# A change to a kernel

A Trainium2 kernel in raw Bass. Each change is traced through the code before it is run; then its result is given, and at the end why.

## The inputs

From the reference program:

~~~python
kernel_name = 'mk_adaln_d1_jaxref_r8_f899e5'
~~~

The reference program's inputs, by name, type and shape:

~~~text
L0_attn_x: float32 [8, 512, 128]
L0_attn_w_qkv: float32 [384, 128]
L0_attn_w_swiglu: float32 [256, 128]
L0_attn_w_out: float32 [128, 128]
L0_ffn_gate_w: float32 [16, 128]
L0_ffn_w1: float32 [16, 128, 512]
L0_ffn_w2: float32 [16, 512, 128]
L0_c: float32 [8, 128]
L0_wmod: float32 [128, 768]
~~~

## The kernel

This version passes the check below. Parts that the changes do not touch are left out, as marked.

~~~python
import concourse.bass as bass
from concourse import mybir
from contextlib import ExitStack
def adaln_attention_moe(
    nc: bass.Bass,
    x_d: bass.AP,
    w_qkv_d: bass.AP,
    w_swiglu_d: bass.AP,
    w_out_d: bass.AP,
    gate_w_d: bass.AP,
    w1_d: bass.AP,
    w2_d: bass.AP,
    c_d: bass.AP,
    wmod_d: bass.AP,
    out_d: bass.AP,
):
    f32 = mybir.dt.float32
    f32r = mybir.dt.float32r
    bf16 = mybir.dt.bfloat16
    i32 = mybir.dt.int32
    ALU = mybir.AluOpType
    ACT = mybir.ActivationFunctionType
    X = mybir.AxisListType.X
    P = 128
    NB, T, D = x_d.shape
    NJ = T // P
    NTOK = NB * T
    NE, _, FF = w1_d.shape
    NF = FF // P
    CAP = int(1.25 * NTOK / NE)
    CAP += CAP % 2
    NSLOT = NE * CAP
    NPAIR = NE // 2
    PS = 2 * CAP
    NS = PS // P
    EPS_RMS = 1.1920929e-07
    EPS_LN = 1e-05
    NOWHERE = 1 << 20
    C_X1, C_GB, C_TOK, C_PROB, ROW = D, 2 * D, 3 * D, 3 * D + 1, 3 * D + 2
    SA, CA, GA, SB, CB, GB = range(6)
    disp_d = nc.dram_tensor("dispatched_rows", [NSLOT, ROW], f32, kind="Internal").ap()
    ctx = ExitStack()
    with ctx:
        def sb(name, shape, dt=f32):
            return ctx.enter_context(nc.sbuf_tensor(name, shape, dt))
        def sem(name):
            return ctx.enter_context(nc.semaphore(name))
        bank01 = ctx.enter_context(nc.psum_tensor("bank01", [P, 1024], f32))
        bank67 = ctx.enter_context(nc.psum_tensor("bank67", [P, 1024], f32))
        bank2, bank3, bank4, bank5 = [
            ctx.enter_context(nc.psum_tensor(f"bank{n}", [P, 512], f32)) for n in (2, 3, 4, 5)]
        ps_qk = bank01[:, :].rearrange("p (j c) -> p j c", j=NJ)
        ps_t = bank2[:, :]
        ps_rank = bank2[:, 0:NJ * NE]
        ps_v = bank3[:, :].rearrange("p (j c) -> p j c", j=NJ)
        ps_mh = bank3[:, 0:NJ]
        ps_w = bank4[:, :]
        ps_logit = bank4[:, 0:NJ * NE]
        ps_kv = bank5[:, :]
        ps_u = bank67[:, 0:512]
        ps_g = bank67[:, 512:1024]
        ps_xt = bank01[:, 0:PS]
        ps_y = bank67[:, 0:PS]
        ps_h = [bank2, bank3, bank4]
        ps_o = [bank5[:, 0:CAP], bank67[:, PS:PS + CAP]]
        ident = sb("ident", [P, P])
        tri = sb("tri", [P, T])
        ones = sb("ones", [P, T])
        tri_b = sb("tri_b", [P, P], bf16)
        ones_b = sb("ones_b", [P, P], bf16)
        eps = sb("eps", [P, 4])
        rev_i = sb("rev_i", [P, NJ * NE], i32)
        rev = sb("rev", [P, NJ, NE])
        tokid = sb("tokid", [P, NTOK // P], i32)
        blank = sb("blank", [P, ROW])
# ... lines 76 to 100 left out
        NHT = 5
# ... lines 102 to 109 left out
        w1 = [sb(f"w1_{n}", [P, 2, FF]) for n in range(2)]
        w2 = [sb(f"w2_{n}", [P, 2, NF, D]) for n in range(2)]
        w1h, w1l = [[sb(f"{name}{n}", [P, 2, NF, P], f32r) for n in range(2)]
                    for name in ("w1h", "w1l")]
        RING = 4
        hin, rest, HT, xth, xtl = [], [], [], [], []
        with ExitStack() as routed:
            def expert_buffers(buffers, name, shape, n, dt=f32):
                for m in range(len(buffers), n):
                    buffers.append(routed.enter_context(nc.sbuf_tensor(f"{name}{m}", shape, dt)))
            expert_buffers(hin, "hin", [P, NS, D], RING)
            expert_buffers(rest, "rest", [P, NS, ROW - D], RING)
            expert_buffers(HT, "HT", [P, NF, CAP], 2)
            expert_buffers(xth, "xth", [P, PS], 2, f32r)
            expert_buffers(xtl, "xtl", [P, PS], 2, f32r)
            expert_buffers(w1, "w1_", [P, 2, FF], RING)
            expert_buffers(w2, "w2_", [P, 2, NF, D], RING)
            OT = routed.enter_context(nc.sbuf_tensor("OT", [P, PS], f32))
        ewkv = [sb(f"ewkv{n}", [P, NJ, 3, D]) for n in range(2)]
# ... lines 129 to 139 left out
        GT = [sb(f"GT{n}", [P, T]) for n in range(2)]
# ... lines 141 to 159 left out
        slot = sb("slot", [P, NB, NJ], i32)
        yw = junk[:, 0:NS, :]
        x_tiles = x_all[:, :, :, :].rearrange("p b j d -> p (b j) d")
        fin = [x_tiles[:, n * NS:(n + 1) * NS, :] for n in range(RING)]
        rows = sb("rows", [P, NB, NJ, ROW])
        x_in = [sem(f"x_in{n}") for n in range(NB)]
        c_in, wmod_in, w_in, blank_out = [sem(n) for n in ("c_in", "wmod_in", "w_in", "blank_out")]
        mod1_done = sem("mod1_done")
        ones_done = sem("ones_done")
        consts, c_step, mod_ps, mod_step, mod_done = [
            sem(n) for n in ("consts", "c_step", "mod_ps", "mod_step", "mod_done")]
        pool_setup = sem("pool_setup")
        wt_ps, wt_done, diag_done, row_ps, row_done = [
            sem(n) for n in ("wt_ps", "wt_done", "diag_done", "row_ps", "row_done")]
        (ln1_st, ln1_mv, ln1_ln, ln1_rs, xh_done, xhT_ps, hT_done, hsq_done, mh_ps,
         qk_ps, v_ps, ssq_done, nrm_a, nrm_b, nrl_done, nrr_done,
         ew_done, kv_done) = [sem(n) for n in (
             "ln1_st", "ln1_mv", "ln1_ln", "ln1_rs", "xh_done", "xhT_ps", "hT_done", "hsq_done",
             "mh_ps", "qk_ps", "v_ps", "ssq_done", "nrm_a",
             "nrm_b", "nrl_done", "nrr_done", "ew_done", "kv_done")]
        (eqT_ps, ekT_ps, kvT_ps, wsum_done, kvsum_done, den_done, lden_done, rden_done, yT_done, u_ps, g_ps,
         gc_done, eg_done, lg_done, sg_done, gs_done, GT_done) = [sem(n) for n in (
             "eqT_ps", "ekT_ps", "kvT_ps", "wsum_done", "kvsum_done", "den_done", "lden_done", "rden_done",
             "yT_done", "u_ps", "g_ps", "gc_done", "eg_done", "lg_done", "sg_done", "gs_done",
             "GT_done")]
        (x1_ps, x1_done, ln2_st, ln2_mv, ln2_ln, ln2_rs, nm2_done, xh2_done, xh2T_ps, h2T_done, h2_ps,
         h2_done, logit_ps, mx_done, dl_done, pe_done, psm_done, prob_done, cand_done, best_done,
         oh_done, seen_done, rank_ps, rk_done, rank_done, sl_done, slot_done,
         gb_in) = [sem(n) for n in (
             "x1_ps", "x1_done", "ln2_st", "ln2_mv", "ln2_ln", "ln2_rs", "nm2_done", "xh2_done", "xh2T_ps",
             "h2T_done", "h2_ps", "h2_done", "logit_ps", "mx_done", "dl_done", "pe_done",
             "psm_done", "prob_done", "cand_done", "best_done", "oh_done",
             "seen_done", "rank_ps", "rk_done", "rank_done", "sl_done", "slot_done", "gb_in")]
        pool_past = sem("pool_past")
        w1h_done, w1l_done, xth_done = sem("w1h_done"), sem("w1l_done"), sem("xth_done")
        x1_out, scattered = sem("x1_out"), sem("scattered")
        w1_in = [sem(f"w1_in{n}") for n in range(RING)]
        w2_in = [sem(f"w2_in{n}") for n in range(RING)]
        hin_in = [sem(f"hin_in{n}") for n in range(RING)]
        rest_in = [sem(f"rest_in{n}") for n in range(RING)]
        final_out = [sem(f"final_out{n}") for n in range(RING)]
        xt_ps, xt_done, h_ps, h_done, o_ps, o_done, y_ps, yw_done, fin_done = [
            sem(n) for n in ("xt_ps", "xt_done", "h_ps", "h_done", "o_ps", "o_done", "y_ps",
                             "yw_done", "fin_done")]
        def after(eng, s, b, lag=0):
            if isinstance(b, int) and b - lag < 0:
                return
            eng.wait_ge(s, b + 1 - lag)
        def carry_waits(eng, s):
            eng.sem_inc(s, 1)
        freed = {"w": (mod1_done, 1)}
        def claim(pe, bank, reader, b):
            if bank in freed:
                pe.wait_ge(*freed[bank])
            freed[bank] = (reader, b + 1)
        def weigh_sums(eng, b):
            after(eng, rden_done, b)
            after(eng, kvsum_done, b)
            after(eng, g_ps, b, 1)
            after(eng, u_ps, b, 1)
            eng.tensor_tensor(yT[:, :], kvsum[b % 2][:, :], rden[:, :], ALU.mult).then_inc(yT_done, 1)
        def silu(eng, b):
            after(eng, gc_done, b)
            after(eng, sg_done, b)
            after(eng, GT_done, b, 1)
            eng.tensor_tensor(gs[:, :], gc[:, :], sg[:, :], ALU.mult).then_inc(gs_done, 1)
        HEAD = CAP // P
        LAST_PARTS = ((NPAIR - 1, 0, HEAD), (NPAIR, HEAD, NS))
        LAST = NPAIR - 1
        block = ctx.enter_context(nc.Block())
        @block.sync
        def _(sp):
            sp.dma_start(c_sb[:, :], c_d).then_inc(c_in, 16)
            x_v = x_d.rearrange("b (j p) d -> p b j d", p=P)
            sp.dma_start(x_all[:, 0, :, :], x_v[:, 0, :, :]).then_inc(x_in[0], 16)
            sp.dma_start(wmod[:, :, :], wmod_d.rearrange("i (m d) -> i m d", m=6)
                         ).then_inc(wmod_in, 16)
            sp.dma_start(wqkv[:, :, :], w_qkv_d.rearrange("(m e) d -> e m d", m=3)).then_inc(w_in, 16)
            sp.dma_start(wsw[:, :, :], w_swiglu_d.rearrange("(m e) d -> e m d", m=2)).then_inc(w_in, 16)
            sp.dma_start(wout[:, :], w_out_d).then_inc(w_in, 16)
            sp.dma_start(gw[:, :], gate_w_d).then_inc(w_in, 16)
            for b in range(1, NB):
                sp.dma_start(x_all[:, b, :, :], x_v[:, b, :, :]).then_inc(x_in[b], 16)
            sp.wait_ge(pool_setup, 8)
            disp_v = disp_d.rearrange("(n p) c -> p n c", p=P)
            for q in range(NPAIR):
                sp.dma_start(disp_v[:, q * NS:(q + 1) * NS, :],
                             blank[:, :].unsqueeze(1).to_broadcast([P, NS, ROW])).then_inc(blank_out, 16)
            def load_w1(i):
                if i >= RING:
                    sp.wait_ge(w1l_done, i - RING + 1)
                sp.dma_start(w1[i % RING][:, :, :], w1_d[2 * i:2 * i + 2, :, :].rearrange("e d f -> d e f")
                             ).then_inc(w1_in[i % RING], 16)
            def load_w2(i):
                if i >= RING:
                    sp.wait_ge(o_ps, 2 * (i - RING) + 2)
                sp.dma_start(w2[i % RING][:, :, :, :].rearrange("p e f d -> p e (f d)"),
                             w2_d[2 * i:2 * i + 2, :, :].rearrange("e (p f) d -> p e (f d)", f=NF)
                             ).then_inc(w2_in[i % RING], 16)
            for i in range(2):
                load_w1(i)
                load_w2(i)
            sp.wait_ge(row_done, 4)
            for b in range(NB):
                sp.dma_start(rows[:, b, :, C_GB:C_GB + D],
                             gb_row[:, b, :].unsqueeze(1).to_broadcast([P, NJ, D])).then_inc(gb_in, 16)
            for b in range(NB):
                sp.wait_ge(x1_done, b + 1)
                sp.dma_start(out_d[b, :, :].rearrange("(j p) d -> p j d", p=P),
                             rows[:, b, :, C_X1:C_X1 + D]).then_inc(x1_out, 16)
            sp.wait_ge(scattered, 16 * NB * NJ)
            def slots_of(i):
                return disp_d[i * PS:(i + 1) * PS, :].rearrange("(n p) c -> p n c", p=P)
            def load_h2(i):
                if i >= RING:
                    sp.wait_ge(xt_ps, i - RING + 1)
                sp.dma_start(hin[i % RING][:, :, :], slots_of(i)[:, :, 0:D]).then_inc(hin_in[i % RING], 16)
            def load_rest(i):
                if i >= RING:
                    sp.wait_ge(final_out[i % RING], 16 * NS)
                sp.dma_start(rest[i % RING][:, :, :], slots_of(i)[:, :, D:ROW]).then_inc(rest_in[i % RING], 16)
            load_h2(0)
            load_h2(1)
            sp.wait_ge(x1_out, 16 * NB)
            for i in range(NPAIR):
                if i + 2 < NPAIR:
                    load_w1(i + 2)
                    load_w2(i + 2)
                load_rest(i)
                if i + 2 < NPAIR:
                    load_h2(i + 2)
            for n in range(RING):
                sp.wait_ge(final_out[n], 16 * NS * NPAIR // RING)
        @block.gpsimd
        def _(pool):
            pool.memset(ident[:, :], 0.0).then_inc(pool_setup, 1)
            pool.memset(tri[:, :], 1.0).then_inc(pool_setup, 1)
            pool.memset(blank[:, :], 0.0).then_inc(pool_setup, 1)
            pool.memset(ones_b[:, :], 1.0).then_inc(pool_setup, 1)
# ... lines 299 to 304 left out
            pool.memset(blank[:, C_TOK:C_TOK + 1].bitcast(i32), NOWHERE).then_inc(pool_setup, 1)
            pool.affine_select(out=ident[:, :], in_=ident[:, :], compare_op=ALU.not_equal, fill=1.0,
                               base=0, pattern=[[-1, P]], channel_multiplier=1).then_inc(consts, 1)
            pool.affine_select(out=tri[:, 0:P], in_=tri[:, 0:P], compare_op=ALU.is_ge, fill=0.0,
                               base=0, pattern=[[1, P]], channel_multiplier=-1).then_inc(consts, 1)
            pool.wait_ge(consts, 2)
            pool.tensor_copy(tri_b[:, :], tri[:, 0:P]).then_inc(consts, 1)
            rows_t = rows[:, :, :, :].rearrange("p b j c -> p (b j) c")
            pool.tensor_copy(rows_t[:, :, C_TOK].bitcast(i32), tokid[:, :])
            pool.tensor_copy(rev[:, :, :].rearrange("p j e -> p (j e)"), rev_i[:, :]).then_inc(consts, 1)
            pool.memset(ones[:, :], 1.0).then_inc(ones_done, 1)
            def squares(b):
                after(pool, hT_done, b)
                after(pool, mh_ps, b, 1)
                pool.tensor_tensor(hsq[:, :], hT[b % NHT][:, :], hT[b % NHT][:, :], ALU.mult
                                   ).then_inc(hsq_done, 1)
            def count_seen(b):
                after(pool, oh_done, b)
                after(pool, rank_ps, b)
                pool.tensor_tensor(seen[:, :, :], seen[:, :, :], oh[b % 2][:, :, :], ALU.add
                                   ).then_inc(seen_done, 1)
            def scatter(b):
                if b == 0:
                    pool.wait_ge(blank_out, 16 * NPAIR)
                    pool.wait_ge(gb_in, 16 * NB)
                after(pool, prob_done, b)
                after(pool, h2_done, b)
                after(pool, slot_done, b)
                for j in range(NJ):
                    pool.indirect_dma_start(
                        out=disp_d, out_offset=bass.IndirectOffsetOnAxis(ap=slot[:, b, j:j + 1], axis=0),
                        in_=rows[:, b, j, :], in_offset=None, bounds_check=NSLOT - 1,
                        oob_is_err=False).then_inc(scattered, 16)
            squares(0); squares(1); squares(2); silu(pool, 0); squares(3); weigh_sums(pool, 1)
            squares(4); weigh_sums(pool, 2); silu(pool, 1); squares(5); weigh_sums(pool, 3)
            count_seen(0); silu(pool, 3); weigh_sums(pool, 4); scatter(0); squares(6)
            weigh_sums(pool, 5); count_seen(1); squares(7); scatter(1); count_seen(2); scatter(2)
            weigh_sums(pool, 6); count_seen(3); weigh_sums(pool, 7); scatter(3); count_seen(4)
            scatter(4); count_seen(5); scatter(5); count_seen(6); scatter(6); scatter(7)
            pool.wait_ge(x1_out, 16 * NB)
            last_token = pool.to_reg(NTOK - 1)
            def send_tiles(part, i, n0, n1):
                after(pool, fin_done, part)
                carry_waits(pool, pool_past)
                for n in range(n0, n1):
                    pool.indirect_dma_start(
                        out=out_d.rearrange("b t d -> (b t) d"),
                        out_offset=bass.IndirectOffsetOnAxis(
                            ap=rest[i % RING][:, n, C_TOK - D:C_TOK - D + 1].bitcast(i32), axis=0),
                        in_=fin[i % RING][:, n, :], in_offset=None, bounds_check=last_token,
                        oob_is_err=False).then_inc(final_out[i % RING], 16)
            for i in range(LAST):
                send_tiles(i, i, 0, NS)
            for part, n0, n1 in LAST_PARTS:
                send_tiles(part, LAST, n0, n1)
        @block.scalar
        def _(act):
            act.preload_act_table_set("natural_log_exp_and_others")
            def ln1_scale(b):
                after(act, ln1_mv, b)
                act.activation(ln1[:, :], mv1[:, :, 1], ACT.Ln, bias=eps[:, 0:1]).then_inc(ln1_ln, 1)
                act.wait_ge(ln1_ln, b + 1)
                after(act, xh_done, b, 1)
                act.activation(rs1[:, :], ln1[:, :], ACT.Exp, scale=-0.5).then_inc(ln1_rs, 1)
            def modulate1(b):
                after(act, xhT_ps, b)
                after(act, x1_ps, b, NHT)
                if b == 0:
                    act.wait_ge(mod1_done, 1)
                act.activation(hT[b % NHT][:, :], ps_t, ACT.Identity, bias=mod[:, SA, b:b + 1],
                               scale=mod[:, CA, b:b + 1]).then_inc(hT_done, 1)
            def square_sums(b):
                after(act, qk_ps, b)
                after(act, nrm_b, b, 1)
                for j in range(NJ):
                    for m in range(2):
                        last = act.activation(junk[:, 2 * j + m, :], ps_qk[:, j, m * D:(m + 1) * D],
                                              ACT.Square, accum_out=ssq[:, j, m:m + 1])
                last.then_inc(ssq_done, 1)
            def rms_scales(b):
                after(act, nrm_b, b)
                act.activation(nrl[:, :], nrm[:, :], ACT.Ln).then_inc(nrl_done, 1)
                act.wait_ge(nrl_done, b + 1)
                after(act, kv_done, b, 1)
                act.activation(nrr[:, :], nrl[:, :], ACT.Exp, scale=-0.5).then_inc(nrr_done, 1)
# ... lines 390 to 400 left out
            def log_denominator(b):
                after(act, den_done, b)
                after(act, rden_done, b, 1)
                act.activation(lden[:, :], den[:, :], ACT.Ln).then_inc(lden_done, 1)
            def reciprocal(b):
                act.wait_ge(lden_done, b + 1)
                after(act, yT_done, b, 1)
                act.activation(rden[:, :], lden[:, :], ACT.Exp, scale=-1.0).then_inc(rden_done, 1)
            def exp_g(b):
                after(act, gc_done, b)
                after(act, lg_done, b, 1)
                act.activation(eg[:, :], gc[:, :], ACT.Exp, scale=-1.0).then_inc(eg_done, 1)
            def log_g(b):
                act.wait_ge(eg_done, b + 1)
                after(act, sg_done, b, 1)
                act.activation(lg[:, :], eg[:, :], ACT.Ln, bias=eps[:, 2:3]).then_inc(lg_done, 1)
            def sigmoid_g(b):
                act.wait_ge(lg_done, b + 1)
                after(act, gs_done, b, 1)
                act.activation(sg[:, :], lg[:, :], ACT.Exp, scale=-1.0).then_inc(sg_done, 1)
            def ln2_scale(b):
                after(act, ln2_mv, b)
                act.activation(ln2[:, :], mv2[:, :, 1], ACT.Ln, bias=eps[:, 0:1]).then_inc(ln2_ln, 1)
                act.wait_ge(ln2_ln, b + 1)
                after(act, nm2_done, b, 1)
                after(act, xh2_done, b, 1)
                act.activation(rs2[:, :], ln2[:, :], ACT.Exp, scale=-0.5).then_inc(ln2_rs, 1)
            def normalize2(b):
                after(act, nm2_done, b)
                after(act, xh2T_ps, b, 1)
                for j in range(NJ):
                    last = act.activation(xh2[:, j, :], rows[:, b, j, C_X1:C_X1 + D], ACT.Identity,
                                          bias=nm2[:, j:j + 1], scale=rs2[:, j:j + 1])
                last.then_inc(xh2_done, 1)
            def modulate2(b):
                if b == 0:
                    act.wait_ge(mod_done, 1)
                after(act, xh2T_ps, b)
                after(act, logit_ps, b, 1)
                after(act, h2_ps, b, 1)
                act.activation(h2T[:, :], ps_t, ACT.Identity, bias=mod[:, SB, b:b + 1],
                               scale=mod[:, CB, b:b + 1]).then_inc(h2T_done, 1)
            def h2_rows(b):
                after(act, h2_ps, b)
                act.copy(rows[:, b, :, 0:D], ps_g.rearrange("p (j d) -> p j d", d=D)).then_inc(h2_done, 1)
            def exp_logits(b):
                after(act, dl_done, b)
                after(act, psm_done, b, 1)
                act.activation(pe_[:, :, :], dl[:, :, :], ACT.Exp).then_inc(pe_done, 1)
            act.wait_ge(c_in, 16)
            act.activation(c_e[:, :], c_sb[:, :], ACT.Exp, scale=-1.0).then_inc(c_step, 1)
            def keep_weights():
                act.wait_ge(wt_ps, 1)
                act.mul(wqkvT[:, 0:D], bank01[:, 0:D], -1.0)
                act.copy(wqkvT[:, D:3 * D], bank01[:, D:3 * D])
                act.copy(wswT[:, :], bank01[:, 512:512 + 2 * D])
                act.copy(gwT[:, :], bank01[:, 512 + 2 * D:512 + 2 * D + NE]).then_inc(wt_done, 1)
            def keep_row(n):
                dst, src = ((woga, ps_w), (woga, ps_kv), (gb_row, ps_u), (gb_row, ps_t))[n]
                act.wait_ge(row_ps, n + 1)
                half = n % 2
                act.copy(dst[:, 4 * half:4 * half + 4, :], src.rearrange("p (b d) -> p b d", d=D)
                         ).then_inc(row_done, 1)
            ln1_scale(0); keep_weights(); modulate1(0); ln1_scale(1); square_sums(0); modulate1(1)
# ... lines 465 to 479 left out
            log_denominator(7); h2_rows(3); modulate2(4); exp_logits(3); reciprocal(7); normalize2(5)
            exp_g(6); log_g(6); h2_rows(4); exp_logits(4); sigmoid_g(6); modulate2(5); exp_g(7)
            log_g(7); sigmoid_g(7); exp_logits(5); h2_rows(5); ln2_scale(6); normalize2(6)
            modulate2(6); ln2_scale(7); h2_rows(6); exp_logits(6); normalize2(7); modulate2(7)
            h2_rows(7); exp_logits(7)
            HB = 3
            def w1_high(i):
                act.wait_ge(w1_in[i % RING], 16 * (i // RING + 1))
                if i >= 2:
                    act.wait_ge(h_ps, 2 * NF * (i - 1))
                act.copy(w1h[i % 2][:, :, :, :], w1[i % RING][:, :, :].rearrange("p e (m f) -> p e f m", f=NF)
                         ).then_inc(w1h_done, 1)
            def xt_high(i):
                after(act, xt_ps, i)
                if i >= 2:
                    act.wait_ge(h_ps, 2 * NF * (i - 1))
                act.copy(xth[i % 2][:, :], ps_xt).then_inc(xth_done, 1)
            act.preload_act_table_set("gelu_apprx_tanh_and_others")
            w1_high(0)
            w1_high(1)
            xt_high(0)
            def experts(i):
                for c in range(2 * NF):
                    e, f = c // NF, c % NF
                    if c == 2 * NF - 1 and i < LAST:
                        xt_high(i + 1)
                    act.wait_ge(h_ps, 2 * NF * i + c + 1)
                    if f == 0 and i >= 1:
                        act.wait_ge(o_ps, 2 * i - 1 + e)
                    act.activation(HT[e][:, f, :], ps_h[c % HB][:, 0:CAP], ACT.Gelu_apprx_tanh
                                   ).then_inc(h_done, 1)
                if i + 2 < NPAIR:
                    w1_high(i + 2)
# ... lines 513 to 515 left out
        def _(dve):
            def stats1(b):
                dve.wait_ge(x_in[b], 16)
                after(dve, ln1_mv, b, 1)
                for j in range(NJ):
                    last = dve.bn_stats(st1[:, j, :], x_all[:, b, j, :])
                last.then_inc(ln1_st, 1)
            def aggregate1(b):
                dve.wait_ge(ln1_st, b + 1)
                after(dve, ln1_ln, b, 1)
                after(dve, xh_done, b, 1)
                for j in range(NJ):
                    last = dve.bn_aggr(mv1[:, j, :], st1[:, j, :])
                last.then_inc(ln1_mv, 1)
            def normalize1(b):
                after(dve, ln1_rs, b)
                after(dve, xhT_ps, b, 1)
                for j in range(NJ):
                    last = dve.tensor_scalar(xh[:, j, :], x_all[:, b, j, :], mv1[:, j, 0:1],
                                             rs1[:, j:j + 1], ALU.subtract, ALU.mult)
                last.then_inc(xh_done, 1)
            def h_means(b):
                after(dve, mh_ps, b)
                after(dve, nrl_done, b, 1)
                after(dve, nrm_b, b, 1)
                dve.tensor_scalar(nrm[:, 2 * NJ:3 * NJ], ps_mh, 1.0 / D, EPS_RMS, ALU.mult, ALU.add)
                dve.tensor_scalar(mh[:, :], ps_mh, EPS_RMS / D, EPS_RMS * EPS_RMS, ALU.mult, ALU.add
                                  ).then_inc(nrm_a, 1)
            def qk_means(b):
                after(dve, ssq_done, b)
                dve.wait_ge(nrm_a, b + 1)
                dve.scalar_tensor_tensor(nrm[:, 0:2 * NJ].rearrange("p (j m) -> p j m", m=2), ssq[:, :, :],
                                         1.0 / D, mh[:, :].unsqueeze(2).to_broadcast([P, NJ, 2]),
                                         ALU.mult, ALU.add).then_inc(nrm_b, 1)
            def weigh_v(b):
                after(dve, v_ps, b)
                after(dve, ew_done, b)
                t = ewkv[b % 2]
                for j in range(NJ):
                    last = dve.scalar_tensor_tensor(t[:, j, 2, :], ps_v[:, j, :],
                                                    nrr[:, 2 * NJ + j:2 * NJ + j + 1],
                                                    t[:, j, 1, :], ALU.mult, ALU.mult)
                last.then_inc(kv_done, 1)
            def scan_w(b):
                if b == 0:
                    dve.wait_ge(ones_done, 1)
                after(dve, ekT_ps, b)
                after(dve, den_done, b, 1)
                dve.tensor_tensor_scan(wsum[:, :], ones[:, :], ps_w, 1e-06, ALU.mult, ALU.add
                                       ).then_inc(wsum_done, 1)
            def scan_kv(b):
                after(dve, kvT_ps, b)
                after(dve, yT_done, b, 2)
                dve.tensor_tensor_scan(kvsum[b % 2][:, :], ones[:, :], ps_kv, 0.0, ALU.mult, ALU.add
                                       ).then_inc(kvsum_done, 1)
            def denominator(b):
                after(dve, eqT_ps, b)
                dve.wait_ge(wsum_done, b + 1)
                after(dve, lden_done, b, 1)
                dve.scalar_tensor_tensor(den[:, :], ps_g, 1.0, wsum[:, :], ALU.add, ALU.mult
                                         ).then_inc(den_done, 1)
            def clamp_g(b):
                after(dve, g_ps, b)
                after(dve, gs_done, b, 1)
                dve.tensor_scalar(gc[:, :], ps_g, -43.0, None, ALU.max).then_inc(gc_done, 1)
            def gate_u(b):
                after(dve, gs_done, b)
                after(dve, u_ps, b)
                after(dve, x1_ps, b, 2)
                dve.tensor_tensor(GT[b % 2][:, :], gs[:, :], ps_u, ALU.mult).then_inc(GT_done, 1)
            def residual(b):
                after(dve, x1_ps, b)
                dve.tensor_tensor(rows[:, b, :, C_X1:C_X1 + D], x_all[:, b, :, :],
                                  ps_u.rearrange("p (j d) -> p j d", d=D), ALU.add).then_inc(x1_done, 1)
            def stats2(b):
                dve.wait_ge(x1_done, b + 1)
                after(dve, ln2_mv, b, 1)
                for j in range(NJ):
                    last = dve.bn_stats(st2[:, j, :], rows[:, b, j, C_X1:C_X1 + D])
                last.then_inc(ln2_st, 1)
            def aggregate2(b):
                dve.wait_ge(ln2_st, b + 1)
                after(dve, ln2_ln, b, 1)
                after(dve, nm2_done, b, 1)
                for j in range(NJ):
                    last = dve.bn_aggr(mv2[:, j, :], st2[:, j, :])
                last.then_inc(ln2_mv, 1)
            def shift2(b):
                after(dve, ln2_rs, b)
                after(dve, xh2_done, b, 1)
                dve.scalar_tensor_tensor(nm2[:, :], mv2[:, :, 0], -1.0, rs2[:, :], ALU.mult, ALU.mult
                                         ).then_inc(nm2_done, 1)
            def top_value(b):
                after(dve, logit_ps, b)
                lg_v = ps_logit.rearrange("p (j e) -> p j e", e=NE)
                dve.tensor_reduce(mx[:, :], lg_v, X, ALU.max).then_inc(mx_done, 1)
                dve.wait_ge(mx_done, b + 1)
                after(dve, pe_done, b, 1)
                after(dve, cand_done, b, 1)
                dve.tensor_tensor(dl[:, :, :], lg_v, mx[:, :].unsqueeze(2).to_broadcast([P, NJ, NE]),
                                  ALU.subtract).then_inc(dl_done, 1)
            def top_expert(b):
                dve.wait_ge(dl_done, b + 1)
# ... lines 619 to 628 left out
            def top_prob(b):
                after(dve, pe_done, b)
                dve.tensor_reduce(psm[:, :], pe_[:, :, :], X, ALU.add).then_inc(psm_done, 1)
                dve.wait_ge(psm_done, b + 1)
                dve.reciprocal(rows[:, b, :, C_PROB], psm[:, :]).then_inc(prob_done, 1)
            def slots(b):
# ... lines 635 to 645 left out
                dve.scalar_tensor_tensor(slot[:, b, :], sl_a[:, :], float(NE * CAP - 1), sl_o[:, :],
                                         ALU.add, ALU.add).then_inc(slot_done, 1)
            dve.memset(eps[:, 0:1], EPS_LN)
            dve.memset(eps[:, 1:2], 1e-06)
# ... lines 650 to 688 left out
            def diagonal(n):
                dst, m = ((diag_ga, GA), (diag_gb, GB))[n]
                dve.wait_ge(mod_done, 1)
                if n == 0:
                    dve.wait_ge(consts, 4)
                dve.tensor_tensor(dst[:, :, :], ident[:, :].unsqueeze(1).to_broadcast([P, NB, D]),
                                  mod[:, m, :].unsqueeze(2).to_broadcast([P, NB, D]), ALU.mult
                                  ).then_inc(diag_done, 1)
# ... lines 697 to 714 left out
            shift2(4); residual(5); scan_kv(6); stats2(5); aggregate2(5); scan_w(7); denominator(7)
            weigh_v(7); top_value(3); shift2(5); top_expert(3); scan_kv(7); top_prob(3); clamp_g(6)
            slots(3); top_value(4); top_expert(4); top_prob(4); silu(dve, 6); gate_u(6); clamp_g(7)
            slots(4); top_value(5); top_expert(5); residual(6); stats2(6); top_prob(5); aggregate2(6)
            silu(dve, 7); gate_u(7); shift2(6); slots(5); residual(7); stats2(7); aggregate2(7)
            top_value(6); shift2(7); top_expert(6); top_prob(6); slots(6); top_value(7); top_expert(7)
            top_prob(7); slots(7)
            def w1_low(i):
                after(dve, w1h_done, i)
                dve.tensor_tensor(w1l[i % 2][:, :, :, :],
                                  w1[i % RING][:, :, :].rearrange("p e (m f) -> p e f m", f=NF),
                                  w1h[i % 2][:, :, :, :].bitcast(f32), ALU.subtract).then_inc(w1l_done, 1)
            def xt_low(i):
                after(dve, xth_done, i)
                dve.tensor_tensor(xtl[i % 2][:, :], ps_xt, xth[i % 2][:, :].bitcast(f32), ALU.subtract
                                  ).then_inc(xt_done, 1)
            def combine(part, i, n0=0, n1=NS):
                after(dve, y_ps, part)
                dve.wait_ge(rest_in[i % RING], 16 * (i // RING + 1))
                after(dve, fin_done, part, 1)
                for n in range(n0, n1):
                    last = dve.scalar_tensor_tensor(
                        yw[:, n, :], ps_y[:, n * D:(n + 1) * D],
                        rest[i % RING][:, n, C_PROB - D:C_PROB - D + 1],
                        rest[i % RING][:, n, C_GB - D:C_GB], ALU.mult, ALU.mult)
                last.then_inc(yw_done, 1)
                dve.wait_ge(yw_done, part + 1)
                if i >= RING:
                    dve.wait_ge(final_out[i % RING], 16 * NS)
                dve.tensor_tensor(fin[i % RING][:, n0:n1, :], yw[:, n0:n1, :],
                                  rest[i % RING][:, n0:n1, C_X1 - D:C_X1], ALU.add).then_inc(fin_done, 1)
            def experts(i):
                if 1 <= i < LAST:
                    w1_low(i + 1)
                if i >= 1:
                    combine(i - 1, i - 1)
                for e in range(2):
                    dve.wait_ge(o_ps, 2 * i + e + 1)
                    if e == 0:
                        after(dve, y_ps, i, 1)
                    dve.tensor_copy(OT[:, e * CAP:(e + 1) * CAP], ps_o[e]).then_inc(o_done, 1)
                    if e == 0 and i < LAST:
                        xt_low(i + 1)
                    if i == LAST:
                        part, n0, n1 = LAST_PARTS[e]
                        combine(part, i, n0, n1)
            w1_low(0)
            w1_low(1)
            xt_low(0)
            for i in range(NPAIR):
                experts(i)
        @block.tensor
        def _(pe):
            def transpose1(b):
                after(pe, xh_done, b)
                claim(pe, "t", hT_done, b)
                for j in range(NJ):
                    last = pe.transpose(ps_t[:, j * P:(j + 1) * P], xh[:, j, :], ident[:, :])
                last.then_inc(xhT_ps, 1)
            def h_square_sums(b):
                after(pe, hsq_done, b)
                claim(pe, "v", nrm_a, b)
                for j in range(NJ):
                    last = pe.matmul(ps_mh[:, j:j + 1], hsq[:, j * P:(j + 1) * P], tri[:, P:P + 1],
                                     start=True, stop=True)
                last.then_inc(mh_ps, 1)
            def project_qk(b):
                after(pe, hT_done, b)
                if b == 0:
                    pe.wait_ge(wt_done, 1)
                claim(pe, "qk", ew_done, b)
                for j in range(NJ):
                    last = pe.matmul(ps_qk[:, j, :], hT[b % NHT][:, j * P:(j + 1) * P], wqkvT[:, 0:2 * D],
                                     start=True, stop=True)
                last.then_inc(qk_ps, 1)
            def project_v(b):
                after(pe, hT_done, b)
                if b == 0:
                    pe.wait_ge(wt_done, 1)
                claim(pe, "v", kv_done, b)
                for j in range(NJ):
                    last = pe.matmul(ps_v[:, j, :], hT[b % NHT][:, j * P:(j + 1) * P],
                                     wqkvT[:, 2 * D:3 * D], start=True, stop=True)
                last.then_inc(v_ps, 1)
            def to_channels(ps, t, m):
                for j in range(NJ):
                    last = pe.transpose(ps[:, j * P:(j + 1) * P], t[:, j, m, :], ident[:, :])
                return last
            def transpose_q(b):
                after(pe, ew_done, b)
                claim(pe, "g", den_done, b)
                to_channels(ps_g, ewkv[b % 2], 0).then_inc(eqT_ps, 1)
            def transpose_k(b):
                after(pe, ew_done, b)
                claim(pe, "w", wsum_done, b)
                to_channels(ps_w, ewkv[b % 2], 1).then_inc(ekT_ps, 1)
            def transpose_kv(b):
                after(pe, kv_done, b)
                claim(pe, "kv", kvsum_done, b)
                to_channels(ps_kv, ewkv[b % 2], 2).then_inc(kvT_ps, 1)
            def project_g(b):
                after(pe, yT_done, b)
                claim(pe, "g", gc_done, b)
                pe.matmul(ps_g, wswT[:, D:2 * D], yT[:, :], start=True, stop=True).then_inc(g_ps, 1)
            def project_u(b):
                after(pe, yT_done, b)
                claim(pe, "u", GT_done, b)
                pe.matmul(ps_u, wswT[:, 0:D], yT[:, :], start=True, stop=True).then_inc(u_ps, 1)
            def project_out(b):
                after(pe, GT_done, b)
                if b % 4 == 0:
                    pe.wait_ge(row_done, 1 + b // 4)
                claim(pe, "u", x1_done, b)
                for j in range(NJ):
                    pe.matmul(ps_u[:, j * P:(j + 1) * P], hT[b % NHT][:, j * P:(j + 1) * P],
                              diag_ga[:, b, :], start=True, stop=False)
                    last = pe.matmul(ps_u[:, j * P:(j + 1) * P], GT[b % 2][:, j * P:(j + 1) * P],
                                     woga[:, b, :], start=False, stop=True)
                last.then_inc(x1_ps, 1)
            def transpose2(b):
                after(pe, xh2_done, b)
                claim(pe, "t", h2T_done, b)
                for j in range(NJ):
                    last = pe.transpose(ps_t[:, j * P:(j + 1) * P], xh2[:, j, :], ident[:, :])
                last.then_inc(xh2T_ps, 1)
            def logits(b):
                after(pe, h2T_done, b)
                claim(pe, "w", dl_done, b)
                for j in range(NJ):
                    last = pe.matmul(ps_logit[:, j * NE:(j + 1) * NE], h2T[:, j * P:(j + 1) * P], gwT[:, :],
                                     start=True, stop=True)
                last.then_inc(logit_ps, 1)
            def h2_back(b):
                after(pe, h2T_done, b)
                claim(pe, "g", h2_done, b)
                for j in range(NJ):
                    last = pe.transpose(ps_g[:, j * P:(j + 1) * P], h2T[:, j * P:(j + 1) * P], ident[:, :])
                last.then_inc(h2_ps, 1)
            def ranks(b):
                after(pe, oh_done, b)
                after(pe, seen_done, b, 1)
                claim(pe, "t", rk_done, b)
                hot = oh[b % 2]
                pe.matmul(ps_rank, tri_b[:, :], hot[:, :, :].rearrange("p j e -> p (j e)"),
                          start=True, stop=False)
                for j in range(NJ):
                    pe.matmul(ps_rank, ones_b[:, :], seen[:, j, :].unsqueeze(1).to_broadcast([P, NJ, NE]),
                              start=False, stop=False)
                for j in range(NJ - 1):
                    last = pe.matmul(ps_rank[:, (j + 1) * NE:NJ * NE], ones_b[:, :],
                                     hot[:, j, :].unsqueeze(1).to_broadcast([P, NJ - 1 - j, NE]),
                                     start=False, stop=(j == NJ - 2))
                last.then_inc(rank_ps, 1)
            pe.wait_ge(consts, 4)
            pe.wait_ge(c_step, 4)
            pe.transpose(bank3[:, 0:NB], c_s[:, :], ident[0:NB, 0:NB]).then_inc(mod_ps, 1)
            pe.wait_ge(c_step, 5)
            pe.wait_ge(wmod_in, 16)
            for m in (SA, CA):
                last = pe.matmul(bank4[:, m * NB:(m + 1) * NB], wmod[:, m, :], c_T[:, :],
                                 start=True, stop=True)
            last.then_inc(mod_ps, 1)
            def weights_over():
                pe.wait_ge(w_in, 64)
                for m in range(3):
                    pe.transpose(bank01[:, m * D:(m + 1) * D], wqkv[:, m, :], ident[:, :])
                for m in range(2):
                    pe.transpose(bank01[:, 512 + m * D:512 + (m + 1) * D], wsw[:, m, :], ident[:, :])
                pe.transpose(bank01[:, 512 + 2 * D:512 + 2 * D + NE], gw[:, :], ident[0:NE, 0:NE]
                             ).then_inc(wt_ps, 1)
            def modulation_products():
                claim(pe, "v", mod_step, 1)
                for m in (GA, SB, CB, GB):
                    last = pe.matmul(bank3[:, 64 + m * NB:64 + (m + 1) * NB], wmod[:, m, :], c_T[:, :],
                                     start=True, stop=True)
                last.then_inc(mod_ps, 1)
            def row_product(n):
                pe.wait_ge(diag_done, 1 + n // 2)
                bank, dst, lhsT, diag = (
                    ("w", ps_w, wout[:, :], diag_ga), ("kv", ps_kv, wout[:, :], diag_ga),
                    ("u", ps_u, tri[:, P:2 * P], diag_gb), ("t", ps_t, tri[:, P:2 * P], diag_gb))[n]
                claim(pe, bank, row_done, n)
                half = n % 2
                pe.matmul(dst, lhsT, diag[:, 4 * half:4 * half + 4, :].rearrange("p b d -> p (b d)"),
                          start=True, stop=True).then_inc(row_ps, 1)
            weights_over(); transpose1(0); modulation_products(); project_qk(0); h_square_sums(0)
            transpose1(1); project_v(0); row_product(0); row_product(1); project_qk(1); transpose_k(0)
# ... lines 902 to 909 left out
            transpose_q(4); transpose_kv(4); h_square_sums(5); project_u(3); project_v(5)
            project_out(3); transpose2(1); project_g(4); project_u(4); transpose_k(5); transpose1(6)
            transpose_kv(5); transpose_q(5); logits(1); h2_back(1); transpose2(2); project_qk(6)
            transpose1(7); h_square_sums(6); project_out(4); ranks(1); project_g(5); logits(2)
            h_square_sums(7); project_qk(7); h2_back(2); transpose_k(6); ranks(2); project_u(5)
            transpose_q(6); project_v(6); project_out(5); transpose_kv(6); transpose2(3); project_v(7)
            transpose_k(7); transpose_q(7); logits(3); transpose2(4); h2_back(3); transpose_kv(7)
            project_u(6); project_g(6); ranks(3); logits(4); h2_back(4); transpose2(5); project_g(7)
            ranks(4); logits(5); project_out(6); h2_back(5); ranks(5); project_u(7); project_out(7)
            transpose2(6); logits(6); h2_back(6); ranks(6); transpose2(7); logits(7); h2_back(7)
            ranks(7)
            HB = 3
            def xt(i):
                pe.wait_ge(hin_in[i % RING], 16 * (i // RING + 1))
                after(pe, xt_done, i, 1)
                for n in range(NS):
                    last = pe.transpose(ps_xt[:, n * P:(n + 1) * P], hin[i % RING][:, n, :], ident[:, :])
                last.then_inc(xt_ps, 1)
            def rows_back(part, outputs, n0=0, n1=NS):
                pe.wait_ge(o_done, outputs)
                after(pe, yw_done, part, 1)
                for n in range(n0, n1):
                    last = pe.transpose(ps_y[:, n * P:(n + 1) * P], OT[:, n * P:(n + 1) * P], ident[:, :])
                last.then_inc(y_ps, 1)
            def experts(i):
                after(pe, xt_done, i)
                after(pe, w1l_done, i)
                def inner(c):
                    e, f = c // NF, c % NF
                    if c >= HB:
                        pe.wait_ge(h_done, 2 * NF * i + c - HB + 1)
                    elif i >= 1:
                        back = max(q for q in range(2 * NF) if q % HB == c)
                        pe.wait_ge(h_done, 2 * NF * i + (back - 2 * NF + 1))
                    for n, (w, x) in enumerate(((w1h, xth), (w1h, xtl), (w1l, xth))):
                        last = pe.matmul(ps_h[c % HB][:, 0:CAP], w[i % 2][:, e, f, :],
                                         x[i % 2][:, e * CAP:(e + 1) * CAP], start=(n == 0), stop=(n == 2))
                    last.then_inc(h_ps, 1)
                def outer(e):
                    if e == 0:
                        pe.wait_ge(w2_in[i % RING], 16 * (i // RING + 1))
                    if i >= 1:
                        pe.wait_ge(o_done, 2 * i + e - 1)
                    if e == 1:
                        after(pe, yw_done, i, 1)
                    for f in range(NF):
                        pe.wait_ge(h_done, 2 * NF * i + e * NF + f + 1)
                        last = pe.matmul(ps_o[e], w2[i % RING][:, e, f, :], HT[e][:, f, :],
                                         start=(f == 0), stop=(f == NF - 1))
                    last.then_inc(o_ps, 1)
                for c in range(NF):
                    inner(c)
                if i >= 1:
                    rows_back(i - 1, 2 * i)
                for c in range(NF, 2 * NF - 1):
                    inner(c)
                outer(0)
                if i < LAST:
                    xt(i + 1)
                inner(2 * NF - 1)
                if i == LAST:
                    part, n0, n1 = LAST_PARTS[0]
                    rows_back(part, 2 * NPAIR - 1, n0, n1)
                outer(1)
                if i == LAST:
                    part, n0, n1 = LAST_PARTS[1]
                    rows_back(part, 2 * NPAIR, n0, n1)
            xt(0)
            for i in range(NPAIR):
                experts(i)
_INS = ['L0_attn_x', 'L0_attn_w_qkv', 'L0_attn_w_swiglu', 'L0_attn_w_out', 'L0_ffn_gate_w', 'L0_ffn_w1',
        'L0_ffn_w2', 'L0_c', 'L0_wmod']
_OUTS = [((8, 512, 128), 'float32')]
def kernel(**inputs):
    import numpy as _np
    import concourse.bacc as _bacc
    from concourse import mybir as _mybir
    from concourse.bass_utils import run_bass_kernel_spmd as _run
    nc = _bacc.Bacc("TRN2", target_bir_lowering=False, num_devices=1)
    arrays, args = {}, []
    for name in _INS:
        a = _np.ascontiguousarray(inputs[name])
        arrays[f"in_{name}_dram"] = a
        args.append(nc.dram_tensor(f"in_{name}_dram", a.shape, _mybir.dt.from_np(a.dtype), kind="ExternalInput").ap())
    for i, (shape, dtype) in enumerate(_OUTS):
        dt = _mybir.dt.from_np(_np.dtype(dtype))
        args.append(nc.dram_tensor(f"out_{i}_dram", shape, dt, kind="ExternalOutput").ap())
# ... lines 997 to 1001 left out
~~~

## The check

Each version is built for the chip and then run in the instruction-level simulator with its race detector on. The run must end, and the outputs must be finite and agree with the reference within bounds. A version can fail by a data race, a semaphore race, a deadlock, NaN or inf, wrong values, a read of memory that it has not written, or a refusal by the build. The simulator fills memory that was never written with NaN and refuses most reads of bytes that still belong to an earlier tile.

## Change 1, to the kernel above

~~~diff
--- before.py
+++ after.py
@@ -191,6 +191,7 @@
              "psm_done", "prob_done", "cand_done", "best_done", "oh_done",
              "seen_done", "rank_ps", "rk_done", "rank_done", "sl_done", "slot_done", "gb_in")]
         pool_past = sem("pool_past")
+        last_sent = sem("last_sent")
         w1h_done, w1l_done, xth_done = sem("w1h_done"), sem("w1l_done"), sem("xth_done")
         x1_out, scattered = sem("x1_out"), sem("scattered")
         w1_in = [sem(f"w1_in{n}") for n in range(RING)]
@@ -198,6 +199,8 @@
         hin_in = [sem(f"hin_in{n}") for n in range(RING)]
         rest_in = [sem(f"rest_in{n}") for n in range(RING)]
         final_out = [sem(f"final_out{n}") for n in range(RING)]
+        head_in, head_ps, head_high, head_done = [
+            sem(n) for n in ("head_in", "head_ps", "head_high", "head_done")]
         xt_ps, xt_done, h_ps, h_done, o_ps, o_done, y_ps, yw_done, fin_done = [
             sem(n) for n in ("xt_ps", "xt_done", "h_ps", "h_done", "o_ps", "o_done", "y_ps",
                              "yw_done", "fin_done")]
@@ -224,6 +227,7 @@
             after(eng, GT_done, b, 1)
             eng.tensor_tensor(gs[:, :], gc[:, :], sg[:, :], ALU.mult).then_inc(gs_done, 1)
         HEAD = CAP // P
+        CUT = -(-CAP // P)
         LAST_PARTS = ((NPAIR - 1, 0, HEAD), (NPAIR, HEAD, NS))
         LAST = NPAIR - 1
         block = ctx.enter_context(nc.Block())
@@ -273,7 +277,11 @@
             def load_h2(i):
                 if i >= RING:
                     sp.wait_ge(xt_ps, i - RING + 1)
-                sp.dma_start(hin[i % RING][:, :, :], slots_of(i)[:, :, 0:D]).then_inc(hin_in[i % RING], 16)
+                n0 = 0
+                if i == 0:
+                    n0 = CUT
+                    sp.dma_start(hin[0][:, 0:CUT, :], slots_of(0)[:, 0:CUT, 0:D]).then_inc(head_in, 16)
+                sp.dma_start(hin[i % RING][:, n0:, :], slots_of(i)[:, n0:, 0:D]).then_inc(hin_in[i % RING], 16)
             def load_rest(i):
                 if i >= RING:
                     sp.wait_ge(final_out[i % RING], 16 * NS)
@@ -335,6 +343,8 @@
                         out=disp_d, out_offset=bass.IndirectOffsetOnAxis(ap=slot[:, b, j:j + 1], axis=0),
                         in_=rows[:, b, j, :], in_offset=None, bounds_check=NSLOT - 1,
                         oob_is_err=False).then_inc(scattered, 16)
+                    if b == NB - 1:
+                        pool.sem_inc(last_sent, 1)
             squares(0); squares(1); squares(2); silu(pool, 0); squares(3); weigh_sums(pool, 1)
             squares(4); weigh_sums(pool, 2); silu(pool, 1); squares(5); weigh_sums(pool, 3)
             count_seen(0); silu(pool, 3); weigh_sums(pool, 4); scatter(0); squares(6)
@@ -489,15 +499,19 @@
                     act.wait_ge(h_ps, 2 * NF * (i - 1))
                 act.copy(w1h[i % 2][:, :, :, :], w1[i % RING][:, :, :].rearrange("p e (m f) -> p e f m", f=NF)
                          ).then_inc(w1h_done, 1)
-            def xt_high(i):
+            def xt_high(i, c0=0):
                 after(act, xt_ps, i)
                 if i >= 2:
                     act.wait_ge(h_ps, 2 * NF * (i - 1))
-                act.copy(xth[i % 2][:, :], ps_xt).then_inc(xth_done, 1)
+                act.copy(xth[i % 2][:, c0:], ps_xt[:, c0:]).then_inc(xth_done, 1)
+            def head_xt_high():
+                act.wait_ge(head_ps, 1)
+                act.copy(xth[0][:, 0:CAP], ps_xt[:, 0:CAP]).then_inc(head_high, 1)
             act.preload_act_table_set("gelu_apprx_tanh_and_others")
             w1_high(0)
             w1_high(1)
-            xt_high(0)
+            head_xt_high()
+            xt_high(0, CAP)
             def experts(i):
                 for c in range(2 * NF):
                     e, f = c // NF, c % NF
@@ -724,10 +738,14 @@
                 dve.tensor_tensor(w1l[i % 2][:, :, :, :],
                                   w1[i % RING][:, :, :].rearrange("p e (m f) -> p e f m", f=NF),
                                   w1h[i % 2][:, :, :, :].bitcast(f32), ALU.subtract).then_inc(w1l_done, 1)
-            def xt_low(i):
+            def xt_low(i, c0=0):
                 after(dve, xth_done, i)
-                dve.tensor_tensor(xtl[i % 2][:, :], ps_xt, xth[i % 2][:, :].bitcast(f32), ALU.subtract
-                                  ).then_inc(xt_done, 1)
+                dve.tensor_tensor(xtl[i % 2][:, c0:], ps_xt[:, c0:], xth[i % 2][:, c0:].bitcast(f32),
+                                  ALU.subtract).then_inc(xt_done, 1)
+            def head_xt_low():
+                dve.wait_ge(head_high, 1)
+                dve.tensor_tensor(xtl[0][:, 0:CAP], ps_xt[:, 0:CAP], xth[0][:, 0:CAP].bitcast(f32),
+                                  ALU.subtract).then_inc(head_done, 1)
             def combine(part, i, n0=0, n1=NS):
                 after(dve, y_ps, part)
                 dve.wait_ge(rest_in[i % RING], 16 * (i // RING + 1))
@@ -758,9 +776,11 @@
                     if i == LAST:
                         part, n0, n1 = LAST_PARTS[e]
                         combine(part, i, n0, n1)
+            dve.wait_ge(scattered, 16 * NB * NJ)
             w1_low(0)
             w1_low(1)
-            xt_low(0)
+            head_xt_low()
+            xt_low(0, CAP)
             for i in range(NPAIR):
                 experts(i)
         @block.tensor
@@ -922,9 +942,14 @@
             def xt(i):
                 pe.wait_ge(hin_in[i % RING], 16 * (i // RING + 1))
                 after(pe, xt_done, i, 1)
-                for n in range(NS):
+                for n in range(CUT if i == 0 else 0, NS):
                     last = pe.transpose(ps_xt[:, n * P:(n + 1) * P], hin[i % RING][:, n, :], ident[:, :])
                 last.then_inc(xt_ps, 1)
+            def head_xt():
+                pe.wait_ge(head_in, 16)
+                for n in range(CUT):
+                    last = pe.transpose(ps_xt[:, n * P:(n + 1) * P], hin[0][:, n, :], ident[:, :])
+                last.then_inc(head_ps, 1)
             def rows_back(part, outputs, n0=0, n1=NS):
                 pe.wait_ge(o_done, outputs)
                 after(pe, yw_done, part, 1)
@@ -932,10 +957,15 @@
                     last = pe.transpose(ps_y[:, n * P:(n + 1) * P], OT[:, n * P:(n + 1) * P], ident[:, :])
                 last.then_inc(y_ps, 1)
             def experts(i):
-                after(pe, xt_done, i)
+                if i == 0:
+                    pe.wait_ge(head_done, 1)
+                else:
+                    after(pe, xt_done, i)
                 after(pe, w1l_done, i)
                 def inner(c):
                     e, f = c // NF, c % NF
+                    if i == 0 and c == NF:
+                        pe.wait_ge(xt_done, 1)
                     if c >= HB:
                         pe.wait_ge(h_done, 2 * NF * i + c - HB + 1)
                     elif i >= 1:
@@ -974,7 +1004,20 @@
                 if i == LAST:
                     part, n0, n1 = LAST_PARTS[1]
                     rows_back(part, 2 * NPAIR, n0, n1)
+            def keep_running(cols, n=1):
+                for _ in range(n):
+                    pe.matmul(bank5[:, 0:cols], tri[:, 0:P], tri[:, 0:cols], start=True, stop=True)
+            claim(pe, "kv", o_done, 0)
+            pe.wait_ge(slot_done, NB)
+            keep_running(512)
+            for j in range(NJ):
+                pe.wait_ge(last_sent, j + 1)
+                keep_running(416)
+            pe.wait_ge(scattered, 16 * NB * NJ)
+            keep_running(384, 3)
+            head_xt()
             xt(0)
+            keep_running(256)
             for i in range(NPAIR):
                 experts(i)
 _INS = ['L0_attn_x', 'L0_attn_w_qkv', 'L0_attn_w_swiglu', 'L0_attn_w_out', 'L0_ffn_gate_w', 'L0_ffn_w1',
~~~

### Trace

1. The diff, hunk by hunk.
- New semaphores `last_sent`, `head_in`, `head_ps`, `head_high`, `head_done`; new constant `CUT`.
- SP: `load_h2(0)` is split into two DMAs into `hin[0]`, on `head_in` and `hin_in[0]`.
- Pool: `sem_inc(last_sent, 1)` follows each scatter DMA of the last batch.
- ACT: `xt_high(0, CAP)` plus `head_xt_high`, reading `ps_xt` and writing `xth[0]`.
- DVE: `xt_low(0, CAP)` plus `head_xt_low`, reading `ps_xt` and writing `xtl[0]`; a wait on `scattered` precedes `w1_low(0)`.
- PE: `head_xt`, a shortened `xt(0)`, changed waits in `experts(0)`, and `keep_running` matmuls into `bank5`.

2. Sizes. The output is (8, 512, 128), so NB=8, T=512, D=128, NJ=4, NTOK=4096. `ps_xt = bank01[:, 0:PS]` has 1024 columns at most, and PS must be a multiple of 128 for `slots_of`. NE=16 fits: CAP=320, PS=640, NS=5, NPAIR=8. Then HEAD=2 and CUT=3. `bank01` covers banks 0 (columns 0:512) and 1 (512:1024).

3. Are the split loads complete? `hin[0][:, 0:3, :]` goes out on `head_in`, and `[:, 3:, :]` on `hin_in[0]`. `head_xt` waits `head_in >= 16` and reads n=0..2; `xt(0)` waits `hin_in[0] >= 16` and reads n=3,4. For i=4, `n0=0` and the wait is 32, which the second increment on that semaphore supplies. Each semaphore has one DMA in flight, so 16 means landed. Loads match reads.

4. Can the new waits deadlock? `claim(pe, "kv", o_done, 0)` waits for the previous reader, `kvsum_done >= 8`, reached by `scan_kv(7)`. `slot_done >= 8` comes from `slots(7)`. `last_sent` gets four increments for `j+1` up to 4. `scattered` reaches 16*8*4 = 512 from Pool, whose needs precede DVE's new wait. The ACT chain is `w1_high(0)`, `w1_high(1)`, then `head_ps`; `load_w1(0)` and `load_w1(1)` are issued long before. No cycle appears.

5. Does `last_sent` promise more than it holds? A Pool increment after an indirect DMA says nothing about data landing. Only `keep_running` follows those waits, and it reads `tri` and writes `bank5`. Data users wait on `scattered` or on the `hin` loads. It is pacing only.

6. Is `keep_running` legal and safe? `cols` is at most 512 fp32 columns, one bank. `tri` is [128, 512], written in setup and covered by `consts`. `bank5` was last read by `scan_kv(7)`, already claimed. `ps_o[0]` later begins with `start=True`, on the same in-order engine. Nothing reads the filler. This place is sound.

7. Are the halves of `xth[0]` and `xtl[0]` written before use? Expert 0 reads columns 0:320, after `head_done >= 1`, which follows `head_high`. Expert 1 starts at `c == NF` behind `xt_done >= 1`. `xt_low(0, 320)` waits `xth_done >= 1`, whose ACT copy waits `xt_ps >= 1`. Columns 320:384 come from `head_xt`, earlier in PE order than the `xt_ps` increment. For i=1 and i=7, `c0=0` and the old path holds. The values are whole.

8. What orders `xt(0)` against readers of the head in PSUM? `head_xt` writes columns 0:384, all of it in bank 0. ACT then runs `act.copy(xth[0][:, 0:CAP], ps_xt[:, 0:CAP])` and DVE reads `ps_xt[:, 0:CAP]`, both in bank 0. Next on PE is `xt(0)`, with n=3 at columns 384:512, also bank 0, and n=4 in bank 1. Its waits are `hin_in[0] >= 16` and `after(pe, xt_done, 0, 1)`. The latter has b - lag = -1 and returns without a wait. Nothing on PE between `head_xt` and that transpose waits `head_high` or `head_done`; `head_done` is first waited in `experts(0)`, after `xt(0)` and `keep_running(256)`.

9. Does a column-disjoint access matter? The Trainium skill's PSUM page says that a TensorE write and a ScalarE or VectorE access to one bank and quadrant at the same time collide even at disjoint columns, and that guarding belongs at the bank, not the address. All 128 partitions, hence all four quadrants, are touched here. The ACT copy of 320 columns starts on `head_ps`; the transpose of n=3 starts on the second DMA, which was issued right behind the first. Neither waits on the other.

10. Do other accesses meet this rule? `outer(1)` waits `after(pe, yw_done, i, 1)` although `ps_o[1]` (columns 640:960) and `ps_y` (0:640) are disjoint; they share bank 7, so the kernel guards by bank there. A second unguarded pair: `xt_high(0, CAP)` on ACT reads columns 320:640, bank 0 included, after `xt_ps`, while DVE's `head_xt_low` may still read bank 0. ACT does not wait `head_done`. The skill includes reads against reads in the collision.

11. Are other reused banks still covered? `ps_h` uses banks 2, 3 and 4, last read by DVE's `slots(7)` and earlier steps. PE's `head_done` comes from a DVE instruction after those, so the earlier protection through `xt_done` has an equivalent. `xt(1)` waits `xt_done >= 1`, past both partial readers. Parts of `slots` and `exp_qk` are left out, but no finding rests on them.

12. Weighing. Data, counts and liveness hold. What remains is bank 0: the n=3 transpose in `xt(0)` is unordered with the ACT and DVE reads of the head, and ACT's tail read is unordered with DVE's head read. The forecast is a PSUM bank conflict reported as a data race. The doubt is whether the detector counts disjoint columns of one bank as a conflict and whether the second load arrives late enough to hide it.

Verdict before the run: it fails with a data race (chance of passing: 35 in 100).

### Result

The version failed with a data race.

~~~text
PsumBankConflict: PSUM bank conflict (core 0): Activation READ(bank01) and the earlier PE WRITE(bank01) both use PSUM bank 0, partitions 0-31, and nothing orders them: the earlier instruction is PE instruction #493 and engine Activation is only synchronized with PE instructions through #492.
Prior Instruction I-2914 :  PE Matmult wait:S[hin_in0]>=16 out=[dt.float32@bank01_set+384:[[1024, 128], [1, 128]]] in=[dt.float32@ident_set:[[128, 128], [1, 128]], dt.float32@hin0_set+384:[[640, 128], [1, 128]]] start_tensor_calc=True stop_tensor_calc=True is_transpose=True tile_size=(128, 128) tile_position=(0, 0) 
Current Instruction I-1021 : ACT TensorCopy wait:S[head_ps]>=1 out=[dt.float32r@xth0_set:[[640, 128], [1, 320]]] in=[dt.float32@bank01_set:[[1024, 128], [1, 320]]]  update:S[head_high]++1
~~~

## Trying a fix

Step 8 found it: PE #493 (I-2914, `bank01` column 384) is the n=3 transpose of `xt(0)`; ACT's I-1021, woken by `head_ps`, knows only #492. PE must wait for `head_done` before `xt(0)`, which also orders step 10's ACT tail read behind DVE's head read.

~~~diff
--- before.py
+++ after.py
@@ -1017,4 +1017,5 @@
             keep_running(384, 3)
             head_xt()
+            pe.wait_ge(head_done, 1)
             xt(0)
             keep_running(256)
~~~

`head_done` follows DVE's head read, which follows ACT's through `head_high`, so the bank 0 transpose comes after both. ACT's tail read waits `xt_ps`, so it inherits that order. No cycle arises: the head path needs only `head_in` and `head_ps`, both already supplied before this wait. Both split loads remain. The remaining risk is a second fault hidden in left-out lines or in the reused buffers. Chance of passing: 89 in 100.

The patched version passed the check.

The run confirms that the wait clears the message and introduces no deadlock; the patched version was not run on a chip. It cures the fault, but the bank 1 transpose of n=4 now waits too. The forecast's "needs only `head_in` and `head_ps`" is false: ACT first passes `w1_high(1)`, and DVE `w1_low(1)`. Step 10's pair was not tested alone.

## Why change 1 failed

By the Trainium skill's PSUM page, different engines must be kept apart by bank and quadrant, even at disjoint columns. Before the change, one `xt_ps` followed all the transposes, and the next ones waited on `xt_done`. A chip would be harmed if the accesses overlapped: collision errors with wrong reads at disjoint columns were measured there (this kernel on a chip: not run).

The trace in hindsight. The forecast before the first run was right. Step 8 decided it with the missing wait, and step 9 supplied the bank rule. The result settles step 12's doubt: the checker does count disjoint columns of one bank. It also confirms CAP=320 and the 640-column row that step 2 worked out. Step 11 leans on `slots`, partly left out, but no finding rests on it. Step 10's second fault, ACT's tail read against DVE's head read in bank 0, is not in the message. In the patched version `xt_ps` comes after PE's wait on `head_done`, so ACT's tail read follows DVE's head read.

To carry over. When one PSUM result is split into parts with separate semaphores, map each part to its 2 KiB bank, and check that no engine writes or reads a bank that another engine may be using at the same time for another part in the same 32-partition quadrant, even at other columns.
